# A change to a kernel

A Trainium2 kernel in Tile. Each change is traced through the code before it is run; then its result is given, and at the end why.

## The inputs

From the reference program:

~~~python
kernel_name = 'mk_adaln_ffn_d2_seqx_r4_59dd1c'
~~~

The reference program's inputs, by name, type and shape:

~~~text
x: float32 [8, 256, 512]
itok_Bx257_0_4111: int32 [8, 257]
itok_B_37_3939: int32 [8]
itok_B_0_6: int32 [8]
L0_cond_Wq: float32 [512, 512]
L0_cond_Wk: float32 [256, 512]
L0_cond_Wv: float32 [256, 512]
L0_cond_Wo: float32 [512, 512]
L0_cond_q_norm_scale: float32 [64]
L0_cond_k_norm_scale: float32 [64]
L0_cond_k_blocks: float32 [4112, 4, 16, 64]
L0_cond_v_blocks: float32 [4112, 4, 16, 64]
L0_ffn_gate_w: float32 [8, 512]
L0_ffn_W: float32 [512, 512]
L0_ffn_atoms: float32 [64, 4096]
L0_ffn_expert_atom_weights: float32 [8, 64]
L0_ffn_importance: float32 [8, 4096]
L0_ffn_mask_idx: int32 [4096]
L1_cond_W: float32 [512, 512]
L1_cond_A: float32 [8, 16, 512]
L1_cond_Bm: float32 [8, 512, 16]
L1_cond_scalings: float32 [8]
L1_ffn_gate_w: float32 [512, 8]
L1_ffn_fc1_w: float32 [8, 512, 512]
L1_ffn_fc1_b: float32 [8, 512]
L1_ffn_fc2_w: float32 [8, 512, 512]
L1_ffn_fc2_b: float32 [8, 512]
L1_ffn_alpha: float32 [8]
~~~

## The kernel

This version passes the check below. Parts that the changes do not touch are left out, as marked.

~~~python
from contextlib import ExitStack
import concourse.bass as bass
import concourse.tile as tile
from concourse import mybir
from concourse.masks import make_identity
from concourse._compat import with_exitstack
F32 = mybir.dt.float32
I32 = mybir.dt.int32
F32R = mybir.dt.float32r
BF16 = mybir.dt.bfloat16
AF = mybir.ActivationFunctionType
ALU = mybir.AluOpType
# ... lines 13 to 16 left out
B, T, D = 8, 256, 512
N = B * T
NT = N // P
NTB = N // 512
KC = D // P
# ... lines 22 to 28 left out
NS = 4096
NSC = NS // P
ATOMS = 64
# ... lines 32 to 49 left out
def two_layer_kernel(ctx: ExitStack, tc: tile.TileContext, io: dict, out: list):
# ... lines 51 to 135 left out
    def dispatch(oh, ps, tag, fill=lambda n: None, hot=None, meanwhile=lambda: None):
# ... lines 137 to 166 left out
        nc.vector.tensor_scalar(ends[0][:, 4:], size, MAGIC * P, None, ALU.subtract)
        base = route.tile([P, E], F32, name="base")
        nc.vector.tensor_tensor(base, pr[:, 0, :], ends[0][:, 4:], ALU.subtract)
# ... lines 170 to 177 left out
        slot = route.tile([P, NT, E], F32, name="slot")
# ... lines 179 to 189 left out
        first = route.tile([P, 2 * NT], F32, name="first")
        nc.vector.tensor_scalar(
            first, pos, P / 2 - 0.5, MAGIC * P, ALU.subtract, ALU.add
        )
        nc.vector.tensor_scalar(first, first, MAGIC * P, None, ALU.subtract)
        first_b = route.tile([P, 2 * NT], BF16, name="first_b")
        nc.vector.tensor_copy(first_b, first)
        q = route.tile([P, 2 * NT], BF16, name="q")
        nc.vector.tensor_tensor(q, pos, first, ALU.subtract)
# ... lines 199 to 206 left out
        for k in range(CUT):
            ks = slice(k * step, (k + 1) * step)
# ... lines 209 to 274 left out
    def split(dst, src, lo_eng=None):
        hi, lo = dst
        nc.scalar.copy(hi, src)
        (lo_eng or nc.vector).tensor_tensor(lo, src, hi, ALU.subtract)
# ... lines 279 to 284 left out
    def half_tile(pool, tag="big", name="half"):
        return pool.tile([P, 2, KC, D], F32R, name=name, tag=tag)
    def gate_weights(wg, raw, gate_name, pool, ps, tag):
        gw = pool.tile([P, KC, E], F32, name="gw")
        nc.sync.dma_start(gw, io[gate_name].rearrange("(c p) e -> p c e", p=P))
        nc.gpsimd.memset(wg.bitcast(F32), 0.0)
        pw = ps.tile([P, KC, E], F32, name="pw", tag=tag)
        for m in range(KC):
            for k in range(KC):
                nc.tensor.matmul(
                    pw[:, m, :],
                    raw[:, k, m * P : (m + 1) * P],
# ... lines 297 to 301 left out
    def sum_logits(lg, g, tb, ps, tag):
# ... lines 303 to 307 left out
        nc.vector.tensor_reduce(
            lg[:, 4 * tb : 4 * tb + 4, :],
# ... lines 310 to 313 left out
    big = ctx.enter_context(tc.tile_pool(name="big", bufs=10))
    keep = ctx.enter_context(tc.tile_pool(name="keep", bufs=2))
    def big_tile(name, dtype=F32):
        return big.tile([P, 8 * D], dtype, name=name, tag="big")
    with ExitStack() as att:
# ... lines 319 to 327 left out
        nc.sync.dma_start(kv_i, io["kv_lens"].partition_broadcast(P))
        kvf = ap.tile([P, B], F32, name="kvf")
        slot_i = ap.tile([P, B], I32, name="slot_i")
        xsrc = io["xT"].rearrange("(c p) n -> p c n", p=P)
# ... lines 332 to 337 left out
        def slot(n):
            nonlocal now
            now = n
            for _, f in sorted(slot_work.pop(n, []), key=lambda work: work[0]):
                f()
        def split_later(dst, src):
            hi, lo = dst
            later(1, lambda: nc.scalar.copy(hi, src))
            later(2, lambda: nc.vector.tensor_tensor(lo, src, hi, ALU.subtract), 3)
        with ExitStack() as proj:
# ... lines 348 to 354 left out
            pst = proj.enter_context(tc.tile_pool(name="pst", bufs=2, space=PSUM))
            wq = [big.tile([P, KC, 1024], F32R, name=f"wq{a}", tag="big") for a in range(2)]
            wsrc = io["wqkvT"].rearrange("(c p) o -> p c o", p=P)
# ... lines 358 to 360 left out
            nc.sync.dma_start(inv, io["inv_freq"].partition_broadcast(P))
# ... lines 362 to 367 left out
            for n, src in enumerate(("q_scale", "k_scale")):
                nc.sync.dma_start(gain[:, n, :], io[src].partition_broadcast(P))
            wo_raw = stage[1][:, KC:]
            nc.sync.dma_start(wo_raw, io["wo"].rearrange("(c p) o -> p c o", p=P))
            zero = dp.tile([P, 2, E], F32, name="zero")
            nc.vector.memset(zero[:, 0, :], 0.0)
            nc.scalar.copy(zero[:, 1, :], zero[:, 0, :])
# ... lines 375 to 392 left out
            early = big.tile([P, 8, 512], F32, name="early", tag="big")
            w0 = early[:, KC:]
            trig = [P, NT, HALF]
            ang, turn, wrap = (
                early[:, n].rearrange("p (i d) -> p i d", d=HALF) for n in range(3)
            )
            def reduce_angles():
# ... lines 400 to 406 left out
                nc.vector.tensor_scalar(turn, turn, MAGIC, None, ALU.subtract)
                for c in (C1, C2):
                    nc.vector.scalar_tensor_tensor(ang, turn, -c, ang, ALU.mult, ALU.add)
            def cosine_angles():
# ... lines 411 to 414 left out
                both = early[:, :2].rearrange("p n f -> p (n f)")
                nc.vector.tensor_scalar(both, both, PI_CLAMP, -PI_CLAMP, ALU.min, ALU.max)
                nc.vector.tensor_scalar(gain, gain, 1.0, None, ALU.add)
            def sines():
                both = early[:, :2].rearrange("p n f -> p (n f)")
                nc.scalar.activation(aux[:, :2].rearrange("p n f -> p (n f)"), both, AF.Sin)
                nc.sync.dma_start(w0, io["w0T"].rearrange("(c p) o -> p c o", p=P))
            reduce_angles()
            C.update(constants(wp))
            for k in range(KC):
# ... lines 425 to 427 left out
                for n, raw in enumerate((stage[0][:, KC + k, :], stage[1][:, k, :])):
                    ns = slice(n * 512, (n + 1) * 512)
                    split((wq[0][:, k, ns], wq[1][:, k, ns]), raw)
            cosine_angles()
            gain4 = gain.rearrange("p n (v d) -> p (n v) d", v=2)
            def rotation(tb):
                full = [P, 4, 4, HALF]
                for n in range(2):
                    nc.vector.tensor_tensor(
                        turned_gain[:, n].rearrange("p i n (v d) -> p i (n v) d", v=2),
                        gain4[:, None, :, :].to_broadcast(full),
                        trigs[:, 1 - n, 4 * tb : 4 * tb + 4, None, :].to_broadcast(full),
# ... lines 440 to 442 left out
            def load_tables():
                for b in range(B):
                    v = nc.sync.value_load(slot_i[0:1, b : b + 1], min_val=0, max_val=NBLK)
                    nc.sync.dma_start(
                        tab_i[:, b, :],
                        io["table"][b : b + 1, bass.ds(v, NW)]
# ... lines 449 to 462 left out
            def tables():
# ... lines 464 to 503 left out
                    c0 = c * P // BLOCK
                    nc.vector.tensor_tensor(
                        mine[:, :, c, :], dth, tab[:, :, c0 : c0 + ND], ALU.mult
                    )
                yield
                nc.vector.tensor_reduce(krow, mine, AX.X, ALU.add)
                nc.vector.scalar_tensor_tensor(
                    krow,
                    krow,
                    float(BLOCK),
                    off[:, :, None].to_broadcast([P, B, NCK]),
                    ALU.mult,
                    ALU.add,
                )
                yield
                cand16 = idxp.tile([P, B, NCAND], F32, name="cand16")
                nc.vector.tensor_scalar(
                    cand16, tab[:, :, WIN // BLOCK :], float(BLOCK), None, ALU.mult
                )
                nc.vector.tensor_copy(cfirst, cand16)
                yield
                nc.vector.tensor_tensor(cfirst[:, :, 0], cfirst[:, :, 0], low, ALU.add)
                nc.vector.tensor_scalar(clast, cand16, float(BLOCK - 1), None, ALU.add)
                nc.vector.scalar_tensor_tensor(
                    clast[:, :, NCAND - 1],
                    low,
                    -1.0,
                    cand16[:, :, NCAND - 1],
                    ALU.add,
                    ALU.add,
                )
                yield
                nc.vector.tensor_copy(shift, j_i)
                nc.vector.scalar_tensor_tensor(
                    shift, shift, FAR, cand16, ALU.add, ALU.subtract
                )
                yield
                nc.vector.tensor_tensor(
                    shift, shift, low[:, :, None].to_broadcast([P, B, NCAND]), ALU.subtract
                )
                yield
            def find_rows(b, room, part):
                if part == 0:
                    found[b] = room() if callable(room) else room
                m = found[b]
                if part < NCK:
                    row = krow[:, b, part : part + 1]
                    nc.vector.scalar_tensor_tensor(
                        m[:, part, :], clast_r, row, shift_r, ALU.is_ge, ALU.mult
                    )
                    nc.vector.scalar_tensor_tensor(
                        m[:, part, :], cfirst_r, row, m[:, part, :], ALU.is_le, ALU.mult
                    )
                    return
                w = win[:, b, :]
                nc.vector.tensor_reduce(w, m, AX.X, ALU.max)
                has = ap.tile([P, 2, NCK], F32, name="has", bufs=2)
                nc.vector.tensor_scalar(has[:, 0, :], w, 0.5, SKIP, ALU.is_gt, ALU.mult)
                nc.vector.tensor_scalar(has[:, 1, :], w, 0.5, SKIP, ALU.is_lt, ALU.mult)
                nc.vector.tensor_tensor(w, w, krow[:, b, :], ALU.add)
                nc.vector.tensor_tensor(has[:, 0, :], has[:, 0, :], krow[:, b, :], ALU.add)
                nc.vector.tensor_scalar(w, w, -FAR, 0.0, ALU.add, ALU.max)
                nc.vector.tensor_scalar(idx_old[:, b, :], has[:, 0, :], 0.0, None, ALU.max)
                nc.vector.tensor_tensor(idx_new[:, b, :], w, has[:, 1, :], ALU.add)
            def gather(b, chunks, new):
                if b not in kv_of:
                    kv_of[b] = big_tile("kv")
                for c in chunks:
                    rows_c = kv_of[b][:, c * KV : (c + 1) * KV]
                    if new:
                        gathered(rows_c, kv_new, idx_new[:, b, c : c + 1], N - 1)
                    else:
                        gathered(
                            rows_c, io["cache"], idx_old[:, b, c : c + 1], NPOOL * BLOCK - 1
                        )
            flat = delta_d[: D * D, :].rearrange("(c p r) e -> c p r e", p=P, r=D)
            w0e = []
            def delta_base(i):
                k, r = i // 4, (i % 4) * P
                if i == 0:
                    nc.sync.dma_start(delta_d[D * D :, :], zero)
                if r == 0:
                    w0e.append(big.tile([P, D, E], F32, name="w0e", tag="big"))
                nc.scalar.copy(
                    w0e[k][:, r : r + P, :],
                    w0[:, k, r : r + P, None].to_broadcast([P, P, E]),
                )
                if i % 4 == 3:
                    nc.sync.dma_start(flat[k], w0e[k])
            eaw = dp.tile([E, 2, ATOMS], F32, name="eaw")
            imp = dp.tile([P, NSC, E], F32, name="imp")
            mix = dp.tile([P, 2, E], F32R, name="mix")
            atoms = {}
            weighted = dp.tile([P, NSC, E], F32, name="weighted")
            w3 = dp.tile([P, NSC, 3, E], BF16, name="w3")
            mcol_i = dp.tile([P, NSC], I32, name="mcol_i")
            mcol = dp.tile([P, NSC], F32, name="mcol")
            place = dp.tile([P, NSC], F32, name="place")
            count = dp.tile([P, NSC], F32, name="count")
            sums = ap.tile([P, NSC, E], F32, name="sums")
            put = ap.tile([P, NSC], I32, name="put")
            def load_delta_inputs():
                nc.sync.dma_start(eaw[:, 0, :], io["eaw"])
                nc.sync.dma_start(imp, io["impT"].rearrange("(k p) e -> p k e", p=P))
                nc.sync.dma_start(mcol_i, io["mask_idx"].rearrange("(k p) -> p k", p=P))
            emx = dp.tile([E, 1], F32, name="emx")
            esm = dp.tile([E, 1], F32, name="esm")
            def delta_exps():
                nc.vector.tensor_reduce(emx, eaw[:, 0, :], AX.X, ALU.max, negate=True)
                nc.scalar.activation(
                    eaw[:, 0, :], eaw[:, 0, :], AF.Exp, bias=emx, accum_out=esm
                )
                nc.scalar.activation(imp, imp, AF.Exp, scale=-1.0)
            def delta_shares():
                nc.vector.reciprocal(esm, esm)
                nc.vector.tensor_scalar(eaw[:, 0, :], eaw[:, 0, :], esm, None, ALU.mult)
                nc.vector.tensor_copy(eaw[:, 1, :], eaw[:, 0, :])
            def delta_mix():
                pe = atoms["pe"] = psd.tile([P, E], F32, name="pe", tag="pd")
                nc.tensor.transpose(
                    pe, eaw.rearrange("e a k -> e (a k)"), ident[:E, :E]
                )
            def delta_mix_split():
                split((mix[:, 0, :], mix[:, 1, :]), atoms["pe"])
            def delta_sigmoid(n):
                if n == 0:
                    nc.vector.tensor_scalar(imp, imp, 1.0, None, ALU.add)
# ... lines 631 to 652 stand in the diff
                        atoms["ps"][:, k, :],
                        atoms["two"][:, k * P : (k + 1) * P],
                        mix.rearrange("p a e -> p (a e)"),
                        start=True,
                        stop=True,
                    )
            def delta_weights():
                nc.vector.tensor_reduce(
                    weighted,
                    atoms["ps"].rearrange("p k (a e) -> p k e a", a=2),
                    AX.X,
                    ALU.add,
                )
                yield
                nc.vector.tensor_tensor(weighted, weighted, imp, ALU.mult)
                for n in range(3):
                    nc.vector.tensor_copy(w3[:, :, n, :], weighted)
                    if n < 2:
                        nc.vector.tensor_tensor(
                            weighted, weighted, w3[:, :, n, :], ALU.subtract
                        )
                    yield
            def delta_places():
                atoms["row"] = big_tile("mrow", I32)
                nc.sync.dma_start(atoms["row"], io["mask_idx"].partition_broadcast(P))
                nc.vector.tensor_scalar(mcol, mcol_i, -1.0, None, ALU.mult)
                yield
                half_i = dp.tile([P, NSC], I32, name="half_i")
                nc.vector.tensor_scalar(half_i, mcol_i, 9, None, ALU.logical_shift_right)
                drow = dp.tile([P, NSC], F32, name="drow")
                yield
                nc.vector.tensor_copy(drow, half_i)
                nc.vector.tensor_scalar(half_i, mcol_i, D - 1, None, ALU.bitwise_and)
                yield
                nc.vector.tensor_copy(place, half_i)
                nc.vector.scalar_tensor_tensor(
                    place, place, float(D), drow, ALU.mult, ALU.add
                )
                yield
            GR = NSC // 4
            psm_of, same_of = {}, {}
            HG = GR // 2
            def find_same(n):
                tmp = xraw[:, 0, :].rearrange("p (k s) -> p k s", s=P)
                for k in range(HG):
                    kk = n * HG + k
                    nc.scalar.activation(
                        tmp[:, k, :],
                        atoms["row"][:, kk * P : (kk + 1) * P],
                        AF.Square,
                        bias=mcol[:, kk : kk + 1],
                    )
                same = same_of[n] = dw.tile([P, HG, P], BF16, name="same")
                nc.scalar.activation(same, tmp, AF.Relu, bias=1.0, scale=-1.0)
            def count_same(n):
                junk = dw.tile([P, HG, P], BF16, name="junk", bufs=1)
                nc.vector.tensor_tensor(
                    junk,
                    same_of[n],
                    C["above"][:, None, :].to_broadcast([P, HG, P]),
                    ALU.mult,
                )
                nc.vector.tensor_reduce(
                    count[:, n * HG : (n + 1) * HG], junk, AX.X, ALU.add
                )
            def sum_same(n):
                q, half = divmod(n, 2)
                if half == 0:
                    psm_of[q] = psd.tile([P, GR, 3, E], F32, name="psm")
                same = same_of.pop(n)
                for k in range(HG):
                    nc.tensor.matmul(
                        psm_of[q][:, half * HG + k].rearrange("p n e -> p (n e)"),
                        same[:, k, :],
                        w3[:, n * HG + k].rearrange("p n e -> p (n e)"),
                        start=True,
                        stop=True,
                    )
            def put_sums(q):
                ks = slice(q * GR, (q + 1) * GR)
# ... lines 733 to 758 left out
            lo_, hi_ = slice(0, HALF), slice(HALF, HD)
# ... lines 760 to 763 left out
            def job(n):
                i, (h0, h1) = jobs[n]
                return i, slice(h0, h1), h1 - h0, h0 == 0, h1 == NH
            def products(n):
                i, hs, nh, has_q, has_k = job(n)
                cols = slice((i % 4) * P, (i % 4 + 1) * P)
# ... lines 770 to 781 left out
            def squares(n):
# ... lines 783 to 787 left out
                if has_k:
                    nc.scalar.copy(s["row"][:, NH:, :], s["pq"][:, NH:, :])
# ... lines 790 to 792 left out
                rs = s["rs"] = qp.tile([P, NH], F32, name="rs")
                nc.vector.tensor_reduce(rs[:, hs], s["qn"][:, hs], AX.X, ALU.add)
                nc.vector.tensor_scalar(
                    rs[:, hs], rs[:, hs], 1.0 / HD, EPS, ALU.mult, ALU.add
                )
                nc.scalar.activation(rs[:, hs], rs[:, hs], AF.Sqrt)
            def scaled(n):
                i, hs, nh, has_q, has_k = job(n)
                s = state[n]
                rs = s["rs"]
                nc.vector.reciprocal(rs[:, hs], rs[:, hs])
                nc.vector.tensor_tensor(
                    s["qn"][:, hs],
                    s["pq"][:, hs, :],
                    rs[:, hs, None].to_broadcast([P, nh, HD]),
                    ALU.mult,
                )
                s["qb"] = qp.tile([P, NH, HD], F32, name="qb", bufs=1)
                for m, (lo, hi) in enumerate((QUERIES, KEYS)):
                    if not (has_q, has_k)[m]:
                        continue
                    full = [P, hi - lo, HD]
                    for eng, dst, t in ((nc.gpsimd, "qb", 1), (nc.vector, "row", 0)):
                        eng.tensor_tensor(
                            s[dst][:, lo:hi, :],
                            s["qn"][:, lo:hi, :],
                            turned_gain[:, t, i % 4, m, None, :].to_broadcast(full),
                            ALU.mult,
                        )
            def rotated(n):
                i, hs, nh, has_q, has_k = job(n)
                s = state[n]
                row, qb = s["row"], s["qb"]
                nc.vector.tensor_tensor(
                    row[:, hs, lo_], row[:, hs, lo_], qb[:, hs, hi_], ALU.subtract
                )
                nc.vector.tensor_tensor(
                    row[:, hs, hi_], row[:, hs, hi_], qb[:, hs, lo_], ALU.add
                )
                if has_k:
                    rows_i = kv_new[i * P : (i + 1) * P, :]
                    twice = rows_i[:, : 2 * G * HD].rearrange(
                        "p (g v d) -> p g v d", v=2, d=HD
                    )
                    for v in range(2):
                        nc.sync.dma_start(twice[:, :, v, :], row[:, H:NH, :])
                    nc.sync.dma_start(
                        rows_i[:, 2 * G * HD :],
                        row[:, NH:, :].rearrange("p h d -> p (h d)"),
                    )
            def q_split(n):
                s = state[n]
                q2 = s["q2"] = qp.tile([P, H, 2, HD], F32R, name="q2")
                split((q2[:, :, 0, :], q2[:, :, 1, :]), s["row"][:, :H, :], nc.gpsimd)
            def q_turn(n):
                s = state[n]
                s["pt"] = [pst.tile([P, 4, P], F32R, name="pt") for _ in range(2)]
                for h in range(H):
                    nc.tensor.transpose(
                        s["pt"][h // 4][:, h % 4, :],
                        s["q2"][:, h].rearrange("p a d -> p (a d)"),
                        ident_r,
                    )
            def q_put(n):
                i = jobs[n][0]
                if i % 4 == 0:
                    QTs.append(big.tile([P, H, 512], F32R, name="QT", tag="big"))
                cols = slice((i % 4) * P, (i % 4 + 1) * P)
                for u in range(2):
                    nc.scalar.copy(
                        QTs[i // 4][:, 4 * u : 4 * u + 4, cols], state[n]["pt"][u]
                    )
            def x_load(tb, k):
                if k == 0:
                    x2s.append(half_tile(big, name="x2"))
                raw = xraw[:, k, :]
                nc.sync.dma_start(raw, xsrc[:, k, tb * 512 : (tb + 1) * 512])
            def x_first(tb, k):
                nc.scalar.copy(x2s[tb][:, 0, k, :], xraw[:, k, :])
            def x_second(tb, k):
# ... lines 873 to 879 stand in the diff
                atoms["gate"] = gate_weights(wg0, wo_raw, "gate0T", wp, psd, "pd")[1]
            def steps_of(generator, where, slots):
                for n in slots:
                    plan(where, n, next, generator)
            load_delta_inputs()
            load_tables()
            plan(last, 0, delta_exps)
            plan(last, 0, sines)
            plan(last, 0, rotation, 0)
            plan(last, 1, nc.vector.tensor_copy, ident_r, ident)
            plan(last, 1, delta_shares)
            plan(first, 2, delta_mix)
            plan(last, 2, delta_mix_split)
            plan(last, 2, gate_products)
            plan(last, 3, lambda: atoms["gate"]())
            plan(middle, 2, delta_sigmoid, 0)
            plan(middle, 4, delta_sigmoid, 1)
            steps_of(tables(), middle, (3, 3, 5, 5, 6, 6, 7, 7, 8, 8, 9))
            for tb in range(1, NTB):
# ... lines 899 to 923 stand in the diff
            for b in range(2):
                for part in range(NCK + 1):
                    plan(last, 13 + 2 * b + part // 3, find_rows, b, found_room, part)
                plan(last, 15 + 2 * b, gather, b, range(NCK), False)
            NJ = len(jobs)
            for n in range(NJ + 4):
                slot(n)
                for f in first.pop(n, []):
                    f()
                if 0 <= n - 3 < NJ and job(n - 3)[3]:
                    q_turn(n - 3)
                if n < NJ:
# ... lines 936 to 945 stand in the diff
                    f()
                if 0 <= n - 1 < NJ:
                    scaled(n - 1)
                if 0 <= n - 3 < NJ and job(n - 3)[3]:
# ... lines 950 to 956 stand in the diff
        sp = att.enter_context(tc.tile_pool(name="sp", bufs=2))
        ps_o = att.enter_context(tc.tile_pool(name="ps_o", bufs=3, space=PSUM))
        ps_w = att.enter_context(tc.tile_pool(name="ps_w", bufs=1, space=PSUM))
        ps_p = att.enter_context(tc.tile_pool(name="ps_p", bufs=2, space=PSUM))
        ps_s = att.enter_context(tc.tile_pool(name="ps_s", bufs=2, space=PSUM))
        WU = 3 * P
        band = wop.tile([P, WU], F32, name="band")
        nc.gpsimd.memset(band, 0.0)
        nc.gpsimd.affine_select(
            out=band,
            in_=band,
            compare_op=ALU.is_gt,
            fill=NEG,
            base=0,
            pattern=[[1, WU]],
            channel_multiplier=-1,
        )
        nc.gpsimd.affine_select(
            out=band,
            in_=band,
            compare_op=ALU.is_ge,
            fill=NEG,
            base=WIN,
            pattern=[[-1, WU]],
            channel_multiplier=1,
        )
        key_i = sp.tile([P, 2 * WIN], I32, name="key_i", tag="hrow")
        nc.gpsimd.iota(key_i, pattern=[[1, 2 * WIN]], base=-WIN, channel_multiplier=0)
        keyf = wop.tile([P, 2 * WIN], F32, name="keyf")
        nc.vector.tensor_scalar(keyf, key_i, HUGE, None, ALU.mult)
        edge = wop.tile([P, 2, B], F32, name="edge")
        nc.vector.tensor_scalar(edge[:, 0, :], kvf, HUGE, None, ALU.mult)
        nc.vector.tensor_scalar(
            edge[:, 1, :], kvf, float(1 - NBLK * BLOCK), -HUGE, ALU.add, ALU.mult
        )
        steps = [(b, t, u) for b in range(B) for t in range(T // P) for u in range(2)]
        NH4 = 4 * len(steps)
        LAG = 4
        ks_of, e_of, pT_of = {}, {}, {}
        oTs = []
        lg0 = route.tile([P, NT, E], F32, name="lg")
        def key_stack(b, c):
            if c == 0:
                ks_of[b] = big.tile([P, 2, G, 2 * WIN], F32R, name="KS", tag="big")
            pk = ps_o.tile([P, G, P], F32, name="pk", tag="ps_o")
            for g in range(G):
                key = kv_of[b][:, c * KV + g * P : c * KV + (g + 1) * P]
                nc.tensor.transpose(pk[:, g, :], key, ident)
            split_later([ks_of[b][:, a, :, c * P : (c + 1) * P] for a in range(2)], pk)
        def mask_of(b, t):
            return kv_of[b][:, NCK * KV + t * WU : NCK * KV + (t + 1) * WU]
        def masks(b):
            near = sp.tile([P, 2 * WIN], F32, name="near", bufs=1)
            nc.vector.tensor_scalar(
                near, keyf, -1.0, edge[:, 1, b : b + 1], ALU.mult, ALU.add
            )
            nc.vector.scalar_tensor_tensor(
                near, keyf, edge[:, 0, b : b + 1], near, ALU.add, ALU.min
            )
            nc.vector.tensor_scalar(near, near, 0.0, None, ALU.min)
            for t in range(T // P):
                nc.gpsimd.tensor_tensor(
                    mask_of(b, t), band, near[:, t * P : t * P + WU], ALU.add
                )
        def scores(s):
            n, h = divmod(s, 4)
            b, t, u = steps[n]
            e = e_of[s] = sp.tile([P, WU], F32, name="e", bufs=LAG + 1)
            mn = sp.tile([P, 1], F32, name="mn", bufs=LAG + 1)
            sm = sp.tile([P, 1], F32, name="sm", bufs=LAG + 1)
            cols = slice((b % 2) * T + t * P, (b % 2) * T + (t + 1) * P)
            ps = ps_s.tile([P, WU], F32, name="ps")
            for a in range(2):
                nc.tensor.matmul(
                    ps,
                    QTs[b // 2][:, 4 * u + h, cols],
                    ks_of[b][:, a, 2 * u + h // 2, t * P : t * P + WU],
                    start=(a == 0),
                    stop=(a == 1),
                )
# ... lines 1037 to 1050 left out
        def turned(s):
# ... lines 1052 to 1057 left out
            e_of.pop(s)
            later(1, lambda: nc.scalar.copy(pT_of[n][:, h // 2, :, h % 2, :], pp))
        def values(n):
# ... lines 1061 to 1074 left out
            cols = slice((b % 2) * T + t * P, (b % 2) * T + (t + 1) * P)
# ... lines 1076 to 1079 left out
        def gate_block(tb):
            pg = ps_o.tile([P, 512], F32, name="pg", tag="ps_o")
            for k in range(KC):
                for a in range(2):
                    nc.tensor.matmul(
                        pg,
                        wg0[:, k, :],
                        oTs[tb][:, a, k, :],
# ... lines 1088 to 1091 left out
            later(1, lambda: nc.scalar.copy(g, pg[: 2 * E, :]))
# ... lines 1093 to 1096 left out
        def wo_load():
            wo["raw"] = big.tile([P, KC, D], F32, name="woT_raw", tag="big")
            nc.sync.dma_start(wo["raw"], io["woT"].rearrange("(c p) o -> p c o", p=P))
            wo["T"] = half_tile(big, name="woT")
        def wo_split(k):
            split((wo["T"][:, 0, k, :], wo["T"][:, 1, k, :]), wo["raw"][:, k, :], nc.gpsimd)
        def put_row(ph, i):
            hrow = sp.tile([P, D], F32, name="hrow", tag="hrow")
            nc.scalar.copy(hrow, ph)
            nc.sync.dma_start(h_d[i * P : (i + 1) * P, :], hrow)
        def wo_parts(n):
            nonlocal wo_done
            woT = wo["T"]
            for m in range(wo_done, wo_done + n):
                i, k = divmod(m, KC)
                oT = oTs[i // 4]
                cols = slice((i % 4) * P, (i % 4 + 1) * P)
# ... lines 1114 to 1122 left out
                if k == KC - 1:
                    later(1, lambda i=i: put_row(wo_ps.pop(i), i))
# ... lines 1125 to 1128 left out
        def delta_load(k):
            draw[k] = big_tile("draw")
            for half in range(2):
                cut = slice(half * 4 * D, (half + 1) * 4 * D)
# ... lines 1133 to 1137 left out
        def delta_split(k, r, lo_eng):
            rs = slice(r * P, (r + 1) * P)
# ... lines 1140 to 1147 left out
        def between(b, i):
# ... lines 1149 to 1165 left out
            tb = b // 2 - 1
            if tb >= 0:
                if b % 2 == 0:
                    if i == 9:
                        pend["g"] = gate_block(tb)
                    if i == 14:
                        sum_logits(lg0, pend["g"], tb, ps_o, "ps_o")
                if tb < 2 and (i % 2 == 0 or i == 15) and wo_done < 4 * KC * (tb + 1):
# ... lines 1174 to 1203 left out
        assert added == NSC
# ... lines 1205 to 1210 left out
        def fill(n):
            nonlocal filled
            for _ in range(n):
# ... lines 1214 to 1218 left out
                if todo:
                    todo.pop(0)()
# ... lines 1221 to 1234 left out
        nc.vector.tensor_tensor(co0[:, 1, :], top0[:, 1, :], top0[:, 0, :], ALU.subtract)
# ... lines 1236 to 1243 left out
    slots = ctx.enter_context(tc.tile_pool(name="slots", bufs=1))
    cs = ctx.enter_context(ExitStack())
    held = cs.enter_context(tc.tile_pool(name="held", bufs=1))
    def transposed(src, dst, cols):
        pt = ps_t.tile([P, KC, P], F32, name="pt", tag="pt")
# ... lines 1249 to 1252 left out
    def load_raw(src, k, pool, eng):
        raw = pool.tile([P, E, D], F32R, name="raw", tag="big")
        for e in range(0, E, PIECE):
            last = eng.dma_start(raw[:, e : e + PIECE].bitcast(F32), src[k][:, e : e + PIECE])
        return raw, last
    def split_raw(raw, lo_eng=None):
        hi = big.tile([P, E, D], F32R, name="hi", tag="big")
        for e in range(0, E, PIECE):
            es = slice(e, e + PIECE)
            split((hi[:, es], raw[:, es]), raw[:, es].bitcast(F32), lo_eng)
        return hi, raw
    def slot_tile(r, j):
        t = rows.tile([P, D + 8], F32, name="hs", tag="hs", bufs=4)
        at = t[0:1, D : D + 1].bitcast(I32)
        nc.gpsimd.tensor_copy(at, r["expert"][0:1, j : j + 1])
        return t[:, :D], at
    def expert_products(r, js, fetch, parts, finish, after_chunk=None):
        todo = []
        for j in js:
# ... lines 1272 to 1274 left out
            transposed(hs, hT, slice(0, P))
            v = nc.tensor.value_load(at, min_val=0, max_val=E - 1)
            py = ps_m.tile([P, D], F32, name="py", tag="pm")
# ... lines 1278 to 1289 left out
        for j, hT, v, py, at in todo:
            finish(j, py, at)
        return last
    def condition_weights():
        c = {}
        raw = big.tile([P, 2 * KC, D], F32, name="w1_raw", tag="big")
        nc.sync.dma_start(raw[:, :KC], io["w1T"].rearrange("(c p) o -> p c o", p=P))
        nc.sync.dma_start(raw[:, KC:], io["w1"].rearrange("(c p) o -> p c o", p=P))
        w1 = half_tile(big, name="w1")
        split((w1[:, 0], w1[:, 1]), raw[:, :KC])
        c["w1"] = w1
        c["raw"] = raw[:, KC:]
        for name, src in (("b", "b_rows"), ("a", "aT"), ("bT", "bT")):
            t = held.tile([P, D], F32, name=f"{name}_raw")
            c[name] = t
            if name == "bT":
                nc.sync.dma_start(t, io[src])
            else:
                nc.sync.dma_start(
                    t.rearrange("p (c r) -> p c r", c=KC),
                    io[src].rearrange("(c p) r -> p c r", p=P),
                )
        ad_i = held.tile([P, B], I32, name="ad_i")
        nc.sync.dma_start(ad_i, io["adapter_idx"].partition_broadcast(P))
# ... lines 1314 to 1321 left out
        nc.sync.dma_start(scal, io["scal_rows"])
# ... lines 1323 to 1330 left out
    fc = {n: io[f"{n}_w"].rearrange("e (c p) o -> c p e o", p=P) for n in ("fc1", "fc2")}
# ... lines 1332 to 1334 left out
    with ExitStack() as moe:
# ... lines 1336 to 1341 left out
        def put_y(j, py, at):
            yrow = rows.tile([P, D], F32, name="yrow")
            nc.any.tensor_copy(yrow, py)
# ... lines 1345 to 1349 left out
        with tc.issue_after(last.ins):
            wg1 = held.tile([P, KC, P], F32R, name="wg1")
            gw1, gate_split = gate_weights(wg1, cond["raw"], "gate1", held, ps_m, "pm")
# ... lines 1353 to 1366 left out
    route = cs.enter_context(tc.tile_pool(name="route1", bufs=1))
# ... lines 1368 to 1380 left out
    def fetch(i):
# ... lines 1382 to 1386 left out
        nc.sync.dma_start(xt, io["x"][i * P : (i + 1) * P, :])
# ... lines 1388 to 1391 left out
    def combine(i, xt, yas):
# ... lines 1393 to 1400 left out
        pt = ps_t.tile([P, KC, P], F32, name="pt", tag="pt")
        for k in range(KC):
            nc.tensor.transpose(pt[:, k, :], xt[:, k * P : (k + 1) * P], ident)
        cols = slice((i % 4) * P, (i % 4 + 1) * P)
        hi, lo = (x1Ts[i // 4][:, a, :, cols] for a in range(2))
        nc.scalar.copy(hi, pt)
        return lambda: nc.vector.tensor_tensor(lo, pt, hi, ALU.subtract)
    def adapters(tb):
        x1T = x1Ts[tb]
# ... lines 1410 to 1419 left out
        for b in range(2):
            bs = slice(b * T, (b + 1) * T)
            nc.scalar.activation(
                xaf[:, bs], px[:, bs], AF.Copy, scale=use[:, 2 * tb + b : 2 * tb + b + 1]
            )
        xa = xa_all[:, tb]
        xas.append(xa)
        nc.scalar.copy(xa[:, 0], xaf)
        return lambda: nc.vector.tensor_tensor(xa[:, 1], xaf, xa[:, 0], ALU.subtract)
    def gate(tb):
        x1T, xa = x1Ts[tb], xas[tb]
# ... lines 1431 to 1439 left out
        nc.scalar.copy(g, pg[: 2 * E, :])
        return g
    filled = 0
    def condition(i):
        pc = ps_m.tile([P, D], F32, name="pcond", tag="pm")
        x1T, xa = x1Ts[i // 4], xas[i // 4]
        cols = slice((i % 4) * P, (i % 4 + 1) * P)
# ... lines 1447 to 1456 left out
        nc.scalar.copy(grow, pc)
# ... lines 1458 to 1460 left out
    if True:
        got = [fetch(i) for i in range(AHEAD)]
        lo = None
        for i in range(NT + 4):
# ... lines 1465 to 1472 left out
            tb = i // 4 - 1
            if tb >= 0:
                if i % 4 == 0:
                    xa_lo = adapters(tb)
# ... lines 1477 to 1480 left out
                elif i % 4 == 2:
                    g = gate(tb)
                else:
                    sum_logits(lg1, g, tb, ps_a, "pa")
                    if tb < NTB - 1:
# ... lines 1486 to 1490 left out
    def take_weights(k):
        raw, _ = load_raw(fc["fc1"], k, big, nc.gpsimd if k < 2 else nc.sync)
        hi = big.tile([P, E, D], F32R, name="hi", tag="big")
        weights.append((hi, raw))
        lo_eng = nc.gpsimd if k < 2 else nc.vector
        for e in range(0, E, PIECE):
            es = slice(e, e + PIECE)
            pieces.append(((hi[:, es], raw[:, es]), raw[:, es].bitcast(F32), lo_eng))
    def split_pieces(n):
        for _ in range(min(n, len(pieces))):
            split(*pieces.pop(0))
# ... lines 1502 to 1512 left out
    nc.vector.tensor_tensor(lg1, lg1, mx1[:, :, None].to_broadcast(full), ALU.subtract)
# ... lines 1514 to 1519 left out
    nc.sync.dma_start(alpha, io["alpha"].partition_broadcast(P))
    cpart = small.tile([P, 3, 2 * NT], BF16, name="cpart")
    def slot_weights():
# ... lines 1523 to 1535 left out
        for n in range(3):
            nc.vector.tensor_copy(cpart[:, n, :], cof)
            if n < 2:
                nc.vector.tensor_tensor(cof, cof, cpart[:, n, :], ALU.subtract)
# ... lines 1540 to 1571 left out
    with ExitStack() as moe:
# ... lines 1573 to 1577 left out
            return big.tile([P, E, D], F32, name=name, tag="big")
        def bias_load(name, t, e, eng):
            es = slice(e, e + PIECE)
            eng.dma_start(
                t[:, es].rearrange("p e d -> p (e d)"),
                io[name][es].rearrange("e d -> (e d)").partition_broadcast(P),
# ... lines 1584 to 1608 left out
        def add_y(j, py, at):
            yw = biased(py, at, b2)
            nc.scalar.activation(yw, yw, AF.Copy, scale=wslot[:, j : j + 1])
            for c in range(2):
                cs = slice(c * D // 2, (c + 1) * D // 2)
# ... lines 1614 to 1624 left out
        def next_weights(k):
            parts2.append(split_raw(raws[k]))
            if k + 1 < KC:
                raw, last = load_raw(fc["fc2"], k + 1, big, nc.sync)
                raws.append(raw)
# ... lines 1630 to 1668 left out
):
# ... lines 1670 to 1679 left out
    arrays = {
# ... lines 1681 to 1698 left out
        "atoms": L0_ffn_atoms,
# ... lines 1700 to 1717 left out
    io = {
# ... lines 1719 to 1725 left out
    with tile.TileContext(nc, schedule_with_timeline_sim=True) as tc:
        two_layer_kernel(tc, io, out)
# ... lines 1728 to 1730 left out
~~~

## The check

Each version is built for the chip and then run in the instruction-level simulator with its race detector on. The run must end, and the outputs must be finite and agree with the reference within bounds. A version can fail by a data race, a semaphore race, a deadlock, NaN or inf, wrong values, a read of memory that it has not written, or a refusal by the build. The simulator fills memory that was never written with NaN and refuses most reads of bytes that still belong to an earlier tile. Tile gives a tile its slot at its first write; tiles of one tag take their slots in the order in which the code first writes them, while other ready work may be reordered; a deadlock over slots is found when the kernel is built.

## Change 1, to the kernel above

~~~diff
--- before.py
+++ after.py
@@ -631,22 +631,24 @@
                 else:
                     nc.vector.reciprocal(imp, imp)
             CUTS = 8
+            def atoms_raw(q):
+                return early[:, q % 3, :]
             def atoms_load(q):
                 if q == 0:
-                    atoms["raw"] = big_tile("atoms_raw")
                     atoms["two"] = big_tile("atoms_two", F32R)
                     atoms["ps"] = psd.tile([P, NSC, 2 * E], F32, name="pw", tag="pd")
                 qs = slice(q * NS // CUTS, (q + 1) * NS // CUTS)
-                raw = atoms["raw"]
                 for a in range(2):
-                    nc.sync.dma_start(raw[a * ATOMS : (a + 1) * ATOMS, qs], io["atoms"][:, qs])
-            def atoms_split(q):
+                    nc.sync.dma_start(
+                        atoms_raw(q)[a * ATOMS : (a + 1) * ATOMS, :], io["atoms"][:, qs]
+                    )
+            def atoms_first(q):
                 qs = slice(q * NS // CUTS, (q + 1) * NS // CUTS)
-                raw, two = atoms["raw"], atoms["two"]
-                nc.scalar.copy(two[:, qs], raw[:, qs])
-                nc.gpsimd.tensor_tensor(
-                    two[ATOMS:, qs], raw[ATOMS:, qs], two[ATOMS:, qs], ALU.subtract
-                )
+                nc.scalar.copy(atoms["two"][:, qs], atoms_raw(q))
+            def atoms_second(q):
+                qs = slice(q * NS // CUTS, (q + 1) * NS // CUTS)
+                two = atoms["two"][ATOMS:, qs]
+                nc.vector.tensor_tensor(two, atoms_raw(q)[ATOMS:, :], two, ALU.subtract)
             def atoms_products(q):
                 for k in range(q * NSC // CUTS, (q + 1) * NSC // CUTS):
                     nc.tensor.matmul(
@@ -873,7 +875,7 @@
                 nc.gpsimd.tensor_tensor(
                     x2s[tb][:, 1, k, :], xraw[:, k, :], x2s[tb][:, 0, k, :], ALU.subtract
                 )
-            first, middle, last = {}, {}, {}
+            first, second, third, middle, last = {}, {}, {}, {}, {}
             def plan(where, n, f, *args):
                 where.setdefault(n, []).append(lambda: f(*args))
             def gate_products():
@@ -899,25 +901,25 @@
                 for k in range(KC):
                     n = 4 * (tb - 1) + k
                     plan(last, max(n - 1, 0), x_load, tb, k)
-                    plan(last, max(n, 1), x_first, tb, k)
+                    plan(third, max(n, 1), x_first, tb, k)
                     plan(first, max(n, 1) + 1, x_second, tb, k)
                 plan(last, 4 * tb, rotation, tb)
             for i in range(4 * KC):
                 plan(last, 1 + i // 2, delta_base, i)
             for q in range(CUTS):
-                plan(last, 2, atoms_load, q)
-                n = 3 + 2 * q // 3
-                plan(last, n, atoms_split, q)
-                plan(first, n + 2, atoms_products, q)
-            steps_of(delta_places(), last, (8, 8, 9, 9))
-            steps_of(delta_weights(), last, (10, 10, 11, 11))
+                plan(last, max(q, 1), atoms_load, q)
+                plan(second, 3 + q, atoms_first, q)
+                plan(middle, 3 + q, atoms_second, q)
+                plan(first, 4 + q, atoms_products, q)
+            steps_of(delta_places(), last, (11, 11, 11, 11))
+            steps_of(delta_weights(), last, (11, 12, 12, 13))
             for n in range(8):
-                plan(last, 10 + n, find_same, n)
-                plan(last, 11 + n, count_same, n)
-                plan(first, 12 + n, sum_same, n)
+                plan(last, 12 + n, find_same, n)
+                plan(last, 13 + n, count_same, n)
+                plan(first, 14 + n, sum_same, n)
                 if n % 2 == 1:
-                    plan(last, 12 + n, put_sums, n // 2)
-            for n in range(14, 20):
+                    plan(last, 14 + n, put_sums, n // 2)
+            for n in range(16, 20):
                 plan(last, n, add_delta, 1)
             found_room = aux[:, 6:].rearrange("p n f -> p (n f)")[:, : NCK * NCB]
             found_room = found_room.rearrange("p (c j) -> p c j", c=NCK)
@@ -936,10 +938,14 @@
                     products(n)
                 if 0 <= n - 1 < NJ:
                     squares(n - 1)
+                for f in second.pop(n, []):
+                    f()
                 if 0 <= n - 2 < NJ:
                     rotated(n - 2)
                     if job(n - 2)[3]:
                         q_split(n - 2)
+                for f in third.pop(n, []):
+                    f()
                 if 0 <= n - 1 < NJ:
                     norms(n - 1)
                 for f in middle.pop(n, []):
@@ -950,7 +956,7 @@
                     q_put(n - 3)
                 for f in last.pop(n, []):
                     f()
-            assert not first and not middle and not last
+            assert not any((first, second, third, middle, last))
             slot(now + 1)
         wop = att.enter_context(tc.tile_pool(name="wop", bufs=1))
         route = att.enter_context(tc.tile_pool(name="route", bufs=1))
~~~

### Trace

1. The diff, hunk by hunk.
   - Atoms staging: `big_tile("atoms_raw")` (tag "big", 10 slots) goes away. `atoms_raw(q)` returns `early[:, q % 3, :]`, a [128, 512] F32 view. `atoms_split` becomes `atoms_first` (ScalarE copy) and `atoms_second` (VectorE subtract on partitions 64..127, formerly GpSimd).
   - Two dicts, `second` and `third`, are added.
   - Plans: `x_first` moves from `last` to `third`. Atoms load, first, second and products get new slots. `delta_places`, `delta_weights`, `find_same`, `count_same`, `sum_same` and `put_sums` move later. `add_delta` starts at 16 instead of 14.
   - Main loop: `second` runs after `squares`, `third` after `q_split`. The closing assert covers five dicts.

2. Shapes. NS = 4096 and CUTS = 8, so each cut is 512 columns. `early` is [P, 8, 512], so `early[:, q % 3, :]` is [128, 512]. The DMA writes partitions 0..63 and 64..127 from `io["atoms"][:, qs]`, 64 rows each. `two[:, qs]` is [128, 512] F32R. All shapes agree.

3. Does the room in `early` hold something live? `w0 = early[:, KC:]` with KC = 4 covers blocks 4..7. `ang, turn, wrap` are blocks 0, 1, 2, each NT*HALF = 16*32 = 512 columns when HALF is 32. `sines` reads `early[:, :2]`, planned as `plan(last, 0, sines)`. `reduce_angles()` and `cosine_angles()` are called before the loop. `atoms_load` has first trip q=0 at max(0,1)=1 in `last`, after slot 0. So cuts 0 and 1 overwrite blocks 0 and 1 after the Sin was issued, and the DMA waits on ScalarE's read through Tile's WAR tracking of one tile. The trig values then live in `aux[:, :2]`; `rotation` reads `trigs`, whose definition is left out. The Sin output is aux, so `trigs` as aux is consistent, but no printed line says so. `found_room` uses `aux[:, 6:]`, not `early`.

4. Tile lifetime. `early` is a slot of tag "big" from its first write. Its last use was w0 in `delta_base`, i up to 15, planned at last 1+15//2 = 8. Now the last use is `atoms_second` at q=7, slot 10. Releases follow the last accessor, so `early` holds its slot until slot 10, while `atoms_raw` no longer takes a slot.

5. The order of loads against reads, by hand. Load q at last max(q,1): loads 0 and 1 at 1, 2 at 2, 3 at 3, up to 7 at 7. `atoms_first(q)` sits at second 3+q, `atoms_second(q)` at middle 3+q.
   - Block 0: load 0 at last 1; first 0 at second 3; second 0 at middle 3; load 3 at last 3. `last` runs after `second` and `middle` of the same n, so load 3 follows both readers.
   - Block 1: load 1 at last 1; readers at slot 4; load 4 at last 4. Fine.
   - Middle trip q=5, block 2: load 5 at last 5, after readers of q=2 at slot 5 (second, middle). Its own readers are at slot 8.
   - Last trip q=7, block 1: load 7 at last 7 after the readers of q=4 at slot 7. Readers at slot 10.
   Each overwrite is traced after both reads, so it is a WAR dependency and not lost data.

6. Products q at first 4+q, after second 3+q and middle 3+q. Last is slot 11. `mix` is split at last 2 from `pe` made at first 2, so it is ready before slot 4. Is `delta_mix` fed? `delta_shares` at last 1. Yes.

7. PSUM tag "pd" in `psd`. `atoms["ps"]` takes a slot at its first write, now products 0 at slot 4; before it was first 5. Other users of "pd": `pe` (first 2, read last 2) and `pw` of gate_weights (created in `gate_products` at last 2, read by `atoms["gate"]()` at last 3). Is `atoms["ps"]` first written after `pw`'s reader? Products 0 at first 4 comes after last 3. Even with one buffer, the order is pe, pw(gate), atoms ps, each freed before the next. `atoms_load(0)` calls `psd.tile` at last 1, before `pw`, but the slot is given at first write. Before, `tile()` was called at last 2, ahead of `delta_mix_split`. Also harmless.

8. `psm` has its own default tag. First write moves to slot 14, reads by `put_sums` at last 15, 17, 19, 21. `sum_same(n)` at first 14+n, n=7 gives 21. Is slot 21 inside the loop? The loop runs n in range(NJ + 4), with jobs left out. `plan(last, 4 * tb, ...)` and the prior layout reached 19, and `range(14, 20)` for `add_delta` shows slots to 19. find_rows for b=1 uses last 15 + part//3, and gather at 17. NT = 16 jobs minimum gives slots 0..19; `jobs` carries head ranges (h0, h1), and `job` computes has_q and has_k, which implies some row tiles split into two jobs. If NJ were 16, `plan(last, 21, ...)` and first 20, 21 would never pop and the assert would fire. `job(n)[3]` as has_q guards, and `cols` use i rather than n, so NJ exceeds 16 is plausible. `q_turn(n-3)` requires has_q with all `H` heads, so the jobs are queries-plus-keys, queries-only or keys-only; `state[n]["row"][:, :H]` needs q whole in one job.

9. How large is NJ? In the old code the highest slots were put_sums at last 19, products at first 3+14//3+2, `add_delta` 19, x_second first 13, find_rows 15+NCK//3. All fit NJ=16. `x_load` at n-1 with tb = (n+1)//4 and `rotation(tb)` at last 4*tb pace x blocks at four jobs per block: `plan(third, max(n,1), x_first)` for tb=1..3, x2 of tb=3 complete at first 12. `rotation(3)` at last 12 replaces `turned_gain`, whose `i % 4` users in `scaled(n-1)` at slot 12 precede it, handling job 11 of tb 2; job 12 is scaled at slot 13. That pacing matches exactly one job per i through job 12. So any split jobs could only be among i 12..15. A split row tile at the end would raise NJ to 17 or more, and slot 21 needs NJ >= 18.

10. Resolve the assert question. `jobs` sits in left-out lines 760 to 763, right before `job`, so NJ is not printed. The final rows could be split (keys first so that kv_new finishes early). The comparison `h0 == 0, h1 == NH` exists only when some job is partial, and putting keys of the last blocks ahead of their queries adds one job per split block. The new plan's tail, `range(16, 20)` with `put_sums` at 21, is an internal contrast: `add_delta` from 16 to 19 stops at 19 as before. With four split blocks NJ = 20, slots 0..23, and 21 fits. The deciding line is left out; the verdict cannot rest on it.

11. `add_delta(1)` runs at last 16..19 (four) instead of six; leftovers are handled by line 1174's `assert added == NSC` in the attention phase. `put_sums(q)` for q=0 is planned at last 15, before `add_delta` at 16. q=1 at last 17: by then add_delta was called twice, at 16 and 17, and GR = 8 columns of q=0 are available. Through 19, four added columns all lie inside q=0. `add_delta` is presumably a column scatter by `put`, with left-out lines; four calls need fewer than eight prepared.

12. `delta_weights` yields: one, then three in the loop, four yields, four `next` calls at 11, 12, 12, 13. All `w3` parts are written by 13; `sum_same` starts at 14. The first `next` reads `atoms["ps"]` at last 11, after products 7 at first 11. `imp` is finished at middle 4. `delta_places` has four yields and four calls at 11: `mcol` precedes `find_same` at last 12, and `place` precedes `put_sums` at 15.

13. `find_same` scratch `tmp = xraw[:, 0, :]` needs 4*128 = 512 columns. The x reads of `xraw[:, 0]` end with x_second(3, 0) at first 9, and find_same starts at 12. `x_first` at third max(n,1) follows x_load at last n-1. tb=1, k=0,1: loads at last 0, x_first at third 1, load k=0 of tb=2 at last 3, and x_second (1,0) at first 2. Covered. `dw` tag "same": same(n) is written at last 12+n, read by count_same last 13+n and sum_same first 14+n; the distance is as before.

14. Legality of `atoms_second`: both inputs in SBUF start at partition 64, output at 64, same quadrant, in place elementwise. F32R output and input match the earlier GpSimd form; `split` uses VectorE with the same dtypes. `atoms_first` rounds all 128 partitions, then rows 64..127 become raw minus rounded. The values are as before.

15. Slot pool "big". Dropping `atoms_raw` frees a slot; `early` stays until 10, `mrow` is allocated at slot 11, w0e tiles at 1, 3, 5, 7 and QT at q_put for i%4==0. At slot 11, `atoms_raw` formerly held a slot to about 7 and mrow came at 8. Now mrow lives longer, to slot 19 instead of 17; kv for b=0, 1 arrives at 15 and 17. Held near 19: mrow, aux, three QT, two kv, x2 of the last block, wq0, wq1. Earlier at 17 much the same set stood with mrow, so the growth is a delay, and releases of x2 and wq do not depend on mrow.

16. Weighing. The riskiest new access is the reload of `early[:, q % 3]`, closed by load q+3 standing in `last` of slot 3+q after both readers. The remaining doubt is whether NJ + 4 exceeds 21. The forecast is a pass.

Verdict before the run: it passes the check (chance of passing: 80 in 100).

### Result

The version passed the check.

## Why change 1 passed

A near version deadlocked:

~~~text
DeadlockException: Deadlock detected!
Tile x2_905 (needed by I-963, InstTensorCopy from kernel.py::873) is waiting for a slot of tag 'big' of pool 'big' (bufs=10); all of that tag's slots are held by QT_585, QT_902, atoms_raw_492, atoms_two_493, aux_145, early_146, w0e_907, wq0_107, wq1_108, x2_590.
Tile pt_994 (needed by I-996, InstMatmult from kernel.py::853) is waiting for a slot of tag 'pt' (without tag= or offset=, a tile's tag is its name) of pool 'pst' (bufs=2); all of that tag's slots are held by pt_915, pt_916.
If the tiles on a line above must be live at the same time, raise bufs= for their tag or give some of them another tag.
[cut]
~~~

From that version to this one (the hunks that bear on the fault; one other is left out):

~~~diff
--- before.py
+++ after.py
@@ -632,22 +632,22 @@
                     nc.vector.reciprocal(imp, imp)
             CUTS = 8
+            def atoms_raw(q):
+                return early[:, q % 3, :]
             def atoms_load(q):
                 if q == 0:
-                    atoms["raw"] = big_tile("atoms_raw")
                     atoms["two"] = big_tile("atoms_two", F32R)
                     atoms["ps"] = psd.tile([P, NSC, 2 * E], F32, name="pw", tag="pd")
                 qs = slice(q * NS // CUTS, (q + 1) * NS // CUTS)
-                raw = atoms["raw"]
                 for a in range(2):
-                    nc.sync.dma_start(raw[a * ATOMS : (a + 1) * ATOMS, qs], io["atoms"][:, qs])
+                    nc.sync.dma_start(
+                        atoms_raw(q)[a * ATOMS : (a + 1) * ATOMS, :], io["atoms"][:, qs]
+                    )
             def atoms_first(q):
                 qs = slice(q * NS // CUTS, (q + 1) * NS // CUTS)
-                nc.scalar.copy(atoms["two"][:, qs], atoms["raw"][:, qs])
+                nc.scalar.copy(atoms["two"][:, qs], atoms_raw(q))
             def atoms_second(q):
                 qs = slice(q * NS // CUTS, (q + 1) * NS // CUTS)
-                raw, two = atoms["raw"], atoms["two"]
-                nc.vector.tensor_tensor(
-                    two[ATOMS:, qs], raw[ATOMS:, qs], two[ATOMS:, qs], ALU.subtract
-                )
+                two = atoms["two"][ATOMS:, qs]
+                nc.vector.tensor_tensor(two, atoms_raw(q)[ATOMS:, :], two, ALU.subtract)
             def atoms_products(q):
                 for k in range(q * NSC // CUTS, (q + 1) * NSC // CUTS):
@@ -908,5 +908,5 @@
                 plan(last, 1 + i // 2, delta_base, i)
             for q in range(CUTS):
-                plan(last, 2, atoms_load, q)
+                plan(last, max(q, 1), atoms_load, q)
                 plan(second, 3 + q, atoms_first, q)
                 plan(middle, 3 + q, atoms_second, q)
~~~

`"big"` has ten slots. The tight point is `x_first(3, 0)` in `third` of slot 8, the first write of the last x2 tile. Nine slots are then taken: two QT, `atoms_two`, aux, `early`, the last w0e, wq0, wq1 and x2 of tb=2. x2 of tb=3 is the tenth. `return early[:, q % 3, :]` keeps it at ten: the atoms are staged in a tile that `delta_base` needs until `last` 8 anyway.

The near version had the same nine plus `atoms_raw_492`, exactly the ten holders in its message. Its readers run to `atoms_first(7)` at `second` 10, on in-order ScalarE behind `x_first`, and `atoms_second(7)` at `middle` 10, a VectorE subtract that needs that copy's result, so the tile could not be released first. The second line fits: pt_915 and pt_916 wait for `q_put`'s ScalarE copies behind the blocked copy. The rule comes from the message and Tile's slots; ScalarE keeps its written order here because the kernel's `manual_schedule` lists it.

Sharing `early` is safe because load q+3 is issued in `last` of slot 3+q, after both readers of cut q. The original kept `atoms_raw`, but its last split was at `last` 7, before x2 of tb=3 was first written.

On a chip. No chip run of this version is shown, and a pass in the simulator leaves that open.

The trace in hindsight. Step 5 carries the forecast by closing the reuse of `early`. Step 15 names the freed slot but never counts the holders at slot 8, where the near version failed.

Step 7: "ahead of `delta_mix_split`" is false; `atoms_load` was planned after it in `last` 2. Step 9: "x_second first 13" is false; the last one is planned at `first` 12. "tb = (n+1)//4" is false too; at slot n it is (n+1)//4 + 1. Step 11: "called twice, at 16 and 17" is false; `put_sums(1)` is planned before `add_delta` in `last` 17, so once. Its "line 1174's `assert added == NSC`" is false as well: the assert stands after the left-out lines 1174 to 1203, and it checks for leftovers without handling them. Step 15: "mrow lives longer" is false; by its own slots mrow lives later, from 11 to 19 instead of from 8 to 17, which is one slot shorter.

Steps 8 to 10 rest on the left-out `jobs`, and steps 3 and 11 on left-out `trigs` and `add_delta`. The pass settles the assert: slot 21 exists, so NJ is at least 18.

To carry over. When a schedule stretches a staging tile's life, list every holder of its tag at the next tile's first write, and check whether every holder's last accessor is queued behind that write on the same in-order engine or depends, directly or through other instructions, on one that is.
